# A change to a kernel

A Trainium2 kernel in Tile for eight cores. Each change is traced through the code before it is run; then its result is given, and at the end why.

## The inputs

From the reference program:

~~~python
kernel_name = 'mk_xattn_ffn_d1_seqx_r8_c1fb85'
~~~

The reference program's inputs, by name, type and shape, before any split over the cores:

~~~text
x: bfloat16 [32, 64, 128]
ctx_768: bfloat16 [32, 64, 96]
L0_xattn_Wq: bfloat16 [128, 128]
L0_xattn_Wk: bfloat16 [128, 96]
L0_xattn_Wv: bfloat16 [128, 96]
L0_xattn_Wo: bfloat16 [128, 128]
L0_ffn_Wr: bfloat16 [128, 8]
L0_ffn_W1: bfloat16 [8, 128, 512]
L0_ffn_b1: bfloat16 [8, 512]
L0_ffn_W2: bfloat16 [8, 512, 128]
L0_ffn_b2: bfloat16 [8, 128]
~~~

## The kernel

This version passes the check below.

~~~python
import numpy as np
import ml_dtypes
import concourse.bass as bass
from concourse import mybir
BF = mybir.dt.bfloat16
F16 = mybir.dt.float16
F32 = mybir.dt.float32
I32 = mybir.dt.int32
ALU = mybir.AluOpType
ACTF = mybir.ActivationFunctionType
AX = mybir.AxisListType
ET = mybir.EngineType
ROWS = ("core_a", "core_b", "hbm")
E, F, D, H, DK, CAP = 8, 512, 128, 16, 8, 64
SLOTS = E * CAP
STEP = 128
SCALE = float(DK) ** -0.5
SAFE = 1e25
def input_shard_spec():
    return {"x": (ROWS, None, None), "ctx_768": (ROWS, None, None)}
def _consts():
    upper = np.triu(np.ones((128, 128)), 1)
    base = np.tile(np.arange(8) * STEP, (128, 1))
    expand = np.zeros((128, SLOTS))
    for e in range(E):
        expand[e::32, e * CAP : (e + 1) * CAP] = 1
    root = (128 * 1e-5) ** 0.5
    eps = np.full((128, 1), float(ml_dtypes.bfloat16(root / 128)))
    eps[0] += root - eps.sum()
    return np.concatenate([upper, base, expand, eps], 1).astype(ml_dtypes.bfloat16)
def _scalars():
    p = np.arange(128)
    mask = np.stack([(p % 32 // 8 == j) for j in range(4)], 1)
    key = np.stack([STEP * (2 * ch + p // 64) + p % 64 for ch in range(4)], 1)
    e = np.arange(8)
    weight = np.tile(np.concatenate([STEP * e, STEP * (7 - e)]), (128, 1))
    misc = np.stack([p < 64, p >= 64, 64 + p % 64, STEP * p], 1)
    return np.concatenate([mask, key, weight, misc], 1).astype(np.float32)
def kernel(tc, ins, outs):
    nc = tc.nc
    x, ctx, out = ins["x"], ins["ctx_768"], outs[0]
    Wq, Wk, Wv, Wo = (ins["L0_xattn_W" + n] for n in "qkvo")
    Wr, W1, b1, W2, b2 = (ins["L0_ffn_" + n] for n in ("Wr", "W1", "b1", "W2", "b2"))
    V, A, T, G = nc.vector, nc.scalar, nc.tensor, nc.gpsimd
    cst_d = nc.inline_tensor(_consts(), name="cst")
    cf_d = nc.inline_tensor(_scalars(), name="cf")
    with (
        tc.sbuf_pool(name="sb", bufs=1) as sb,
        tc.psum_pool(name="ps", bufs=1) as ps,
        tc.manual_schedule(engines={ET.PE, ET.Activation, ET.DVE, ET.Pool}),
    ):
        def S(shape, dt=BF, name=None):
            return sb.tile(shape, dt, name=name, tag=name)
        banks = [ps.tile([128, 512], F32, name=f"bank{i}", tag=f"bank{i}") for i in range(8)]
        def P(bank, off, shape, name=None):
            n = int(np.prod(shape[1:]))
            v = banks[bank][0 : shape[0], off // 4 : off // 4 + n]
            dims = "abcd"[: len(shape) - 1]
            if len(shape) > 2:
                v = v.rearrange(f"p ({' '.join(dims)}) -> p {' '.join(dims)}", **dict(zip(dims, shape[1:])))
            return v
        def transpose(dst, src, rows=None):
            T.matmul(dst, lhsT=src, rhs=eye[:], start=True, stop=True)
        nc.scalar.preload_act_table_set("natural_log_exp_and_others")
        ct = S([128, 2, 96], BF, "ct")
        eye = S([128, 128], BF, "eye")
        G.memset(eye[:], 0.0)
        G.affine_select(out=eye[:], in_=eye[:], compare_op=ALU.not_equal, fill=1.0, base=0, pattern=[[-1, 128]],
                        channel_multiplier=1)
        xt = S([128, 2, 128], BF, "xt")
        nc.sync.dma_start(out=xt[:], in_=x[:, :, :].flatten_outer_dims().rearrange("(p t) d -> p t d", p=128))
        nc.sync.dma_start(out=ct[:], in_=ctx[:, :, :].flatten_outer_dims().rearrange("(p t) d -> p t d", p=128))
        wq, wk, wv, wo = S([128, 128], BF, "wq"), S([128, 96], BF, "wk"), S([128, 96], BF, "wv"), S([128, 128], BF, "wo")
        wr = S([128, 8], BF, "wr")
        for t, w in ((wk, Wk), (wq, Wq), (wv, Wv), (wo, Wo), (wr, Wr)):
            nc.sync.dma_start(out=t[:], in_=w[:, :])
        w1 = S([128, E, F], BF, "w1")
        nc.sync.dma_start(out=w1[:], in_=W1[:, :, :].rearrange("e d f -> d e f"))
        b1t = S([128, F], BF, "b1t")
        for c in range(4):
            nc.sync.dma_start(out=b1t[32 * c : 32 * c + 8, :], in_=b1[:, :])
        b2t = S([40, D], BF, "b2t")
        for c in range(2):
            nc.sync.dma_start(out=b2t[32 * c : 32 * c + 8, :], in_=b2[:, :])
        w2 = S([128, E, 4, D], BF, "w2")
        nc.sync.dma_start(out=w2[:], in_=W2[:, :, :].rearrange("e (p c) d -> p e c d", c=4))
        cf = S([128, 28], F32, "cf")
        G.dma_start(out=cf[:], in_=cf_d[:, :])
        cst = S([128, 128 + 8 + SLOTS + 1], BF, "cst")
        G.dma_start(out=cst[:], in_=cst_d[:, :])
        epsc = cst[:, 136 + SLOTS : 137 + SLOTS]
        upper, base, expand = cst[:, 0:128], cst[:, 128:136], cst[:, 136 : 136 + SLOTS]
        mask, slotid, weight, misc = cf[:, 0:4], cf[:, 4:8], cf[:, 8:24], cf[:, 24:28]
        iota = S([128, E, CAP], F16, "iota")
        G.iota(iota[:], pattern=[[STEP, E], [1, CAP]], base=0, channel_multiplier=0, allow_small_or_imprecise_dtypes=True)
        ones = S([128, 128], BF, "ones")
        V.memset(ones[:], 1.0)
        eps = S([128, 1], F32, "eps")
        V.memset(eps[:], 1e-5)
        vaug = S([128, 2, H, 2, 9], BF, "vaug")
        V.memset(vaug[:], 0.0)
        for b2_ in range(2):
            V.memset(vaug[64 * b2_ : 64 * b2_ + 64, :, :, b2_, 8:9], 1.0)
        ic = S([128, 2, 128], BF, "ic")
        V.tensor_scalar(out=ic[:, 1], in0=eye[:], scalar1=-1.0 / 128, scalar2=None, op0=ALU.add)
        V.tensor_copy(out=ic[:, 0], in_=eye[:])
        cen = ic[:, 1]
        every = S([128, 8, 2, 128], BF, "every")
        mine = S([128, 2, 128], BF, "mine")
        def warm(n, bank, cols=64, off=0):
            for _ in range(n):
                T.matmul(banks[bank][:, off : off + cols], lhsT=ones[:], rhs=ones[:, 0:cols], start=True, stop=True)
        def warm64(n, bank, cols=128, off=256):
            for _ in range(n):
                for k in range(2):
                    T.matmul(banks[bank][64 * k : 64 * k + 64, off : off + cols], lhsT=ones[:, 0:64], rhs=ones[:, 0:cols],
                             start=True, stop=True, tile_position=(0, 64 * k))
        xTp, cTp = P(0, 0, [128, 2, 128]), P(1, 0, [96, 2, 128])
        wkTp, wqTp, wvTp = P(2, 0, [96, 128]), P(3, 0, [128, 128]), P(7, 1024, [96, 128])
        xcp, kp, qp, rbc, vp = P(0, 0, [128, 2, 128]), P(4, 0, [128, 256]), P(5, 0, [128, 256]), P(6, 0, [128, 256]), P(7, 0, [128, 2, 128])
        sp = [P(g, 0, [128, 2, 4, 64]) for g in range(4)]
        xT = S([128, 2, 128], BF, "xT")
        xc = S([128, 4, 2, 32], BF, "xc")
        cT = S([96, 4, 2, 32], BF, "cT")
        wqT, wkT, wvT = S([128, 128], BF, "wqT"), S([96, 128], BF, "wkT"), S([96, 128], BF, "wvT")
        kT = S([128, 256], BF, "kT")
        km = S([128, 4, 256], BF, "km")
        rb = S([128, 256], BF, "rb")
        qT = S([128, 256], BF, "qT")
        st = S([128, 2, 6], F32, "st")
        mv = S([128, 2, 2], F32, "mv")
        rstd = S([128, 2], F32, "rstd")
        rstd16 = S([128, 2], BF, "rstd16")
        PT = S([128, 4, 2, 4, 64], BF, "PT")
        warm(33, 7)
        for t in range(2):
            V.bn_stats(out=st[:, t, :], in_=xt[:, t, :])
            transpose(xTp[:, t, :], xt[:, t, :])
        for t in range(2):
            V.bn_aggr(out=mv[:, t, :], in_=st[:, t, :])
        A.copy(out=xT[:], in_=xTp[:])
        warm(4, 7)
        for t in range(2):
            transpose(cTp[:, t, :], ct[:, t, :])
        A.activation(out=rstd[:], in_=mv[:, :, 1], func=ACTF.Ln, bias=eps[:])
        A.activation(out=rstd16[:], in_=rstd[:], func=ACTF.Exp, scale=-0.5)
        A.copy(out=cT[:], in_=cTp[:].rearrange("d t (b q) -> d b t q", b=4))
        warm(1, 7)
        transpose(wkTp[:], wk[:])
        T.matmul(xcp[:].rearrange("d t k -> d (t k)"), lhsT=cen, rhs=xT[:].rearrange("d t k -> d (t k)"), start=True, stop=True)
        V.tensor_copy(out=wkT[:], in_=wkTp[:])
        transpose(wqTp[:], wq[:])
        A.copy(out=xc[:], in_=xcp[:].rearrange("d t (b q) -> d b t q", b=4))
        V.tensor_copy(out=wqT[:], in_=wqTp[:])
        for t in range(2):
            T.matmul(rbc[:].rearrange("d (b t q) -> d t b q", b=4, t=2)[:, t], lhsT=rstd16[:, t : t + 1].to_broadcast([128, 128]),
                     rhs=eye[:].rearrange("k (b q) -> k b q", b=4), start=True, stop=True)
        V.tensor_copy(out=rb[:], in_=rbc[:])
        T.matmul(kp[:], lhsT=wkT[:], rhs=cT[:].rearrange("d b t q -> d (b t q)"), start=True, stop=True)
        warm(1, 7)
        T.matmul(qp[:], lhsT=wqT[:], rhs=xc[:].rearrange("d b t q -> d (b t q)"), start=True, stop=True)
        transpose(wvTp[:], wv[:])
        A.copy(out=kT[:], in_=kp[:])
        V.tensor_tensor(out=qT[:], in0=qp[:], in1=rb[:], op=ALU.mult)
        A.activation(out=km[:, 2, :], in_=kp[:], func=ACTF.Copy, scale=mask[:, 2:3])
        G.tensor_tensor(out=km[:, 3, :], in0=kT[:], in1=mask[:, 3:4].to_broadcast([128, 256]), op=ALU.mult)
        for j in range(2):
            V.tensor_scalar(out=km[:, j, :], in0=kT[:], scalar1=mask[:, j : j + 1], scalar2=None, op0=ALU.mult)
        A.copy(out=wvT[:], in_=wvTp[:])
        warm(11, 0)
        slots = S([128, 4, 256], F16, "slots")
        for k in range(2):
            G.iota(slots[64 * k : 64 * k + 64], pattern=[[2 * STEP, 4], [0, 256]], base=k * STEP, channel_multiplier=1,
                   allow_small_or_imprecise_dtypes=True)
        eye16 = S([128, 128], F16, "eye16")
        G.tensor_copy(out=eye16[:], in_=eye[:])
        for j in (2, 0, 3, 1):
            for bp in range(2):
                for b2_ in range(2):
                    cs = slice(128 * bp + 64 * b2_, 128 * bp + 64 * b2_ + 64)
                    for g in range(4):
                        r = slice(32 * g, 32 * g + 32)
                        T.matmul(sp[g][64 * b2_ : 64 * b2_ + 64, bp, j], lhsT=km[r, j, cs], rhs=qT[r, cs],
                                 start=True, stop=True, tile_position=(32 * g, 64 * b2_))
        for p in range(2):
            T.matmul(vp[:, p, :], lhsT=cT[:, 2 * p : 2 * p + 2].rearrange("d b t q -> d (b t q)"), rhs=wvT[:],
                     start=True, stop=True)
        for g in range(4):
            A.activation(out=PT[:, g], in_=sp[g], func=ACTF.Exp, scale=SCALE)
        for b2_ in range(2):
            r = slice(64 * b2_, 64 * b2_ + 64)
            V.tensor_copy(out=vaug[r, :, :, b2_, 0:8], in_=vp[r].rearrange("k b (h d) -> k b h d", h=H))
        warm64(4, 5)
        woP, rp, wop = P(6, 0, [128, 256]), P(6, 1024, [128, 8]), P(7, 0, [128, 8])
        T.matmul(woP[:], lhsT=wo[:], rhs=ic[:].rearrange("k a o -> k (a o)"), start=True, stop=True)
        T.matmul(rp, lhsT=cen, rhs=wr[:], start=True, stop=True)
        wrh = S([128, 2, 8], BF, "wrh")
        V.tensor_copy(out=wrh[:, 0, :], in_=rp)
        V.tensor_tensor(out=wrh[:, 1, :], in0=rp, in1=wrh[:, 0, :], op=ALU.subtract)
        wox = S([128, 256], BF, "wox")
        V.tensor_copy(out=wox[:], in_=woP[:])
        wowr = S([128, 8], BF, "wowr")
        po = [P(b, 0, [128, n, 2, 9]) for b, n in ((4, 8), (5, 4), (6, 4))]
        oTp = [P(2 + i, 0, [128, 128]) for i in range(2)]
        o = S([128, 2, H, 8], BF, "o")
        rden = S([128, H, 2], F32, "rden")
        cum, lg = P(7, 0, [128, 2, 8]), P(0, 0, [128, 2, 8])
        x1c = [P(1, 0, [128, 129]), P(4, 0, [128, 129])]
        def acc(out, lhsT, rhs, start, stop=False, pos=None):
            kw = {} if pos is None else {"tile_position": pos}
            T.matmul(out, lhsT=lhsT, rhs=rhs, start=start, stop=stop, skip_group_check=True, **kw)
        def o_transpose(hh):
            for b2_ in range(2):
                T.matmul(oTp[b2_][64 * hh : 64 * hh + 64], lhsT=o[:, b2_, 8 * hh : 8 * hh + 8].rearrange("q h d -> q (h d)"),
                         rhs=eye[:], start=True, stop=True, tile_position=(0, 64 * hh))
        def pv(g):
            p = po[max(0, g - 1)]
            for j in range(4):
                h = 4 * g + j
                for bp in range(2):
                    T.matmul(p[64 * bp : 64 * bp + 64, h % (8 if g < 2 else 4)].rearrange("q b d -> q (b d)"), lhsT=PT[:, g, bp, j, :],
                             rhs=vaug[:, bp, h].rearrange("k b d -> k (b d)"), start=True, stop=True,
                             tile_position=(0, 64 * bp))
        def normalise(h0, h1):
            hs, p = slice(h0, h1), po[max(0, h0 // 4 - 1)]
            V.reciprocal(out=rden[:, hs], in_=p[:, :, :, 8])
            V.tensor_tensor(out=o[:, :, hs].rearrange("q b h d -> q h b d"), in0=p[:, :, :, 0:8],
                            in1=rden[:, hs].unsqueeze(3).to_broadcast([128, h1 - h0, 2, 8]), op=ALU.mult)
        pv(0)
        pv(1)
        normalise(0, 8)
        warm64(7, 5)
        pv(2)
        normalise(8, 12)
        T.matmul(wop, lhsT=wo[:], rhs=wrh[:, 0, :], start=True, stop=False)
        T.matmul(wop, lhsT=wo[:], rhs=wrh[:, 1, :], start=False, stop=True)
        pv(3)
        normalise(12, 16)
        V.tensor_copy(out=wowr[:], in_=wop)
        o_transpose(0)
        warm64(10, 2)
        o_transpose(1)
        for t in range(2):
            acc(lg[:, t, :], xT[:, t, :], wrh[:, 0, :], t == 0)
            acc(lg[:, t, :], xT[:, t, :], wrh[:, 1, :], False)
        for t in range(2):
            acc(x1c[t][:, 0:128], xT[:, t, :], ic[:, 1], True)
            acc(x1c[t][:, 128:129], ones[:], epsc, False)
            acc(cum[:, t, :], eye[:], base, t == 0)
        bad = S([128, 32], BF, "bad")
        rok = S([128, 2, 32], F32, "rok")
        rd = rden[:].rearrange("p h b -> p (h b)")
        G.tensor_scalar(out=rok[:, 0], in0=rd, scalar1=1.0 / SAFE, scalar2=-512.0, op0=ALU.is_ge, op1=ALU.mult)
        G.tensor_scalar(out=rok[:, 1], in0=rd, scalar1=SAFE, scalar2=None, op0=ALU.is_le)
        G.tensor_tensor(out=rok[:, 0], in0=rok[:, 0], in1=rok[:, 1], op=ALU.mult)
        G.tensor_scalar(out=bad[:, 0:32], in0=rok[:, 0], scalar1=512.0, scalar2=None, op0=ALU.add)
        oT = S([128, 2, 2, 2, 32], BF, "oT")
        def o_evac():
            for b2_, cp in ((0, A.copy), (1, V.tensor_copy)):
                cp(out=oT[:, :, :, b2_, :].rearrange("i t b q -> i b t q"),
                   in_=oTp[b2_].rearrange("i (b t q) -> i b t q", b=2, t=2))
        o_evac()
        def oTt(t):
            return oT[:, t].rearrange("i b c q -> i (b c q)")
        for t in range(2):
            acc(lg[:, t, :], oTt(t), wowr[:], False, True)
        for t in range(2):
            acc(x1c[t][:, 0:128], oTt(t), wox[:, 128:256], False, True)
        yp = P(6, 0, [128, 2, 128])
        for t in range(2):
            acc(yp[:, t], xT[:, t, :], ic[:, 0], t == 0)
            acc(yp[:, t], oTt(t), wox[:, 0:128], False)
        warm(8, 5, 128, 256)
        mx = S([128, 2], F32, "mx")
        V.tensor_reduce(out=mx[:], in_=lg[:], axis=AX.X, op=ALU.max)
        oh = S([128, 2, 8], BF, "oh")
        V.tensor_tensor(out=oh[:], in0=lg[:], in1=mx[:].unsqueeze(2).to_broadcast([128, 2, 8]), op=ALU.is_equal)
        cnt = P(6, 1024, [128, 8])
        for t in range(2):
            acc(cnt, ones[:], oh[:, t, :], False, t == 1)
        acc(P(6, 1056, [128, 32]), ones[:], bad[:], False, True)
        acc(cum[:, 0, :], upper, oh[:, 0, :], False, True)
        acc(cum[:, 1, :], ones[:], oh[:, 0, :], False)
        acc(cum[:, 1, :], upper, oh[:, 1, :], False, True)
        dlt = S([128, 2, 8], F32, "dlt")
        V.tensor_tensor(out=dlt[:], in0=lg[:], in1=mx[:].unsqueeze(2).to_broadcast([128, 2, 8]), op=ALU.subtract)
        ssq = S([128, 2], F32, "ssq")
        sqs = S([128, 2, 129], BF, "sqs")
        xl = S([128, 2, 128], BF, "xl")
        key = S([128, 2], F32, "key")
        scr = S([128, 2, 8], F32, "scr")
        rstd2 = S([128, 2], F32, "rstd2")
        for t in range(2):
            A.activation(out=sqs[:, t], in_=x1c[t], func=ACTF.Square, scale=128.0 ** -0.5, accum_out=ssq[:, t : t + 1])
        A.activation(out=rstd2[:], in_=ssq[:], func=ACTF.Ln)
        A.activation(out=rstd2[:], in_=rstd2[:], func=ACTF.Exp, scale=-0.5)
        for t in range(2):
            V.tensor_copy(out=xl[:, t], in_=x1c[t][:, 0:128])
        nc.scalar.preload_act_table_set("gelu_and_others")
        ovw = S([128, 2, 8], F32, "ovw")
        ovi = S([128, 2], I32, "ovi")
        vb = S([128, 2], F32, "vb")
        same = S([128, 1], F32, "same")
        def rank(t):
            V.scalar_tensor_tensor(out=scr[:, t], in0=cum[:, t], scalar=1.0, in1=oh[:, t], op0=ALU.mult, op1=ALU.mult,
                                   accum_out=key[:, t : t + 1])
        V.scalar_tensor_tensor(out=ovw[:], in0=cnt.unsqueeze(1).to_broadcast([128, 2, 8]), scalar=float(CAP),
                               in1=weight.rearrange("p (k e) -> p k e", k=2), op0=ALU.is_gt, op1=ALU.mult)
        rank(0)
        rank(1)
        V.tensor_reduce(out=ovi[:], in_=ovw[:], axis=AX.X, op=ALU.max)
        w1o, w2o = S([128, 2, F], BF, "w1o"), S([128, 2, 4, D], BF, "w2o")
        _, eid = nc.values_load_multi_w_load_instructions(ovi[0:1, 0:2], engines=[ET.SP], min_val=0, max_val=7 * STEP,
                                                          skip_runtime_bounds_check_because="a maximum of weights 0..7*STEP")
        row = [eid[0], 7 * STEP - eid[1]]
        for k in range(2):
            nc.sync.dma_start(out=w1o[:, k, :], in_=W1[:, :, :].rearrange("e d f -> (e d) f")[bass.ds(row[k], 128), :])
        for k in range(2):
            nc.sync.dma_start(out=w2o[:, k].rearrange("p c d -> p (c d)"),
                              in_=W2[:, :, :].rearrange("e (p c) d -> (e p) (c d)", c=4)[bass.ds(row[k], 128), :])
        pm = S([128, 2, SLOTS], BF, "pm")
        cut = [slice(0, 320), slice(320, 512)]
        gp = [P(4, 0, [128, 320]), P(5, 0, [128, 192])]
        xs = S([128, SLOTS], BF, "xs")
        h = S([128, 4, SLOTS], BF, "h")
        b1v = b1t[:].rearrange("e (p c) -> e c p", c=4)
        w1v = w1[:].rearrange("d e (p c) -> d e c p", c=4)
        hp = [P(c, 0, [128, SLOTS]) for c in range(4)]
        for c in range(4):
            T.matmul(hp[c], lhsT=b1v[32 * c : 32 * c + 8, c, :], rhs=expand[32 * c : 32 * c + 8, :], start=True, stop=False,
                     tile_position=(32 * c, 0))
        warm(4, 5, 128, 256)
        keyp = P(7, 1024, [128, 2, 128])
        key16 = S([128, 2], F16, "key16")
        G.tensor_copy(out=key16[:], in_=key[:])
        for t in range(2):
            acc(keyp[:, t], key16[:, t : t + 1].to_broadcast([128, 128]), eye16[:], False, True)
        ind = S([8, 2], BF, "ind")
        expo = S([8, 128], BF, "expo")
        dio = S([128, 2, CAP], F16, "dio")
        pmo = S([128, 2, 2, CAP], BF, "pmo")
        keyo = S([128, 1], F32, "keyo")
        keyt = S([128, 2], F32, "keyt")
        th = S([128, 2, 8], F32, "th")
        t1 = S([128, 2, 8], F32, "t1")
        sm = S([128, 2], F32, "sm")
        keyb = S([128, 2, 128], F16, "keyb")
        for t in range(2):
            V.tensor_scalar(out=pm[:, t, :], in0=iota[:].rearrange("p e s -> p (e s)"), scalar1=key[:, t : t + 1],
                            scalar2=rstd2[:, t : t + 1], op0=ALU.is_equal, op1=ALU.mult)
            for i in range(2):
                T.matmul(gp[i], lhsT=xl[:, t, :], rhs=pm[:, t, cut[i]], start=(t == 0), stop=(t == 1))
        vd = S([128, 2], F32, "vd")
        hpo = P(7, 0, [128, 4, 128])
        V.tensor_copy(out=keyb[:], in_=keyp)
        G.tensor_copy(out=vb[:, 0:1], in_=ovi[:, 0:1])
        G.tensor_scalar(out=vb[:, 1:2], in0=ovi[:, 1:2], scalar1=-1.0, scalar2=float(7 * STEP), op0=ALU.mult, op1=ALU.add)
        G.tensor_scalar(out=ind[:], in0=vb[0:8], scalar1=misc[0:8, 3:4], scalar2=None, op0=ALU.is_equal)
        G.tensor_copy(out=expo[:].rearrange("p (k s) -> p k s", k=2), in_=ind[:].unsqueeze(2).to_broadcast([8, 2, CAP]))
        G.tensor_tensor(out=dlt[:], in0=dlt[:], in1=rstd2[:].unsqueeze(2).to_broadcast([128, 2, 8]), op=ALU.mult)
        V.scalar_tensor_tensor(out=dio[:], in0=iota[:, 0:1, :].to_broadcast([128, 2, CAP]), scalar=float(CAP),
                               in1=vb[:].unsqueeze(2).to_broadcast([128, 2, CAP]), op0=ALU.add, op1=ALU.add)
        for c in range(4):
            acc(hpo[:, c, :], b1v[0:8, c, :], expo[0:8], c == 0)
        A.copy(out=xs[:, cut[0]], in_=gp[0])
        V.tensor_copy(out=xs[:, cut[1]], in_=gp[1])
        A.activation(out=th[:], in_=dlt[:], func=ACTF.Tanh, scale=0.5)
        G.tensor_scalar(out=same[:], in0=vb[:, 0:1], scalar1=vb[:, 1:2], scalar2=4096.0, op0=ALU.is_equal, op1=ALU.mult)
        G.tensor_copy(out=vd[:, 0:1], in_=vb[:, 0:1])
        G.tensor_tensor(out=vd[:, 1:2], in0=same[:], in1=vb[:, 1:2], op=ALU.add)
        G.tensor_scalar(out=t1[:], in0=th[:], scalar1=-1.0, scalar2=1.0, op0=ALU.mult, op1=ALU.add)
        G.tensor_tensor(out=keyt[:], in0=misc[:, 0:2], in1=vd[:], op=ALU.mult)
        for t in range(2):
            V.tensor_scalar(out=pmo[:, t], in0=dio[:], scalar1=key[:, t : t + 1], scalar2=rstd2[:, t : t + 1],
                            op0=ALU.is_equal, op1=ALU.mult)
        def up(c):
            for e in range(E):
                T.matmul(hp[c][:, e * CAP : (e + 1) * CAP], lhsT=w1v[:, e, c, :], rhs=xs[:, e * CAP : (e + 1) * CAP],
                         start=False, stop=(e == E - 1))
            A.activation(out=h[:, c, :], in_=hp[c], func=ACTF.Gelu)
        gpo = P(6, 1536, [128, 128])
        xso = S([128, 128], BF, "xso")
        up(0)
        up(1)
        for t in range(2):
            acc(gpo, xl[:, t, :], pmo[:, t].rearrange("p k s -> p (k s)"), False, t == 1)
        up(2)
        up(3)
        V.reciprocal(out=t1[:], in_=t1[:])
        V.tensor_reduce(out=sm[:], in_=t1[:], axis=AX.X, op=ALU.add)
        V.tensor_copy(out=xso[:], in_=gpo)
        pmT = S([128, 5, 2, 128], BF, "pmT")
        V.tensor_tensor(out=pmT[:, 0:4].rearrange("p c t k -> p c (t k)"),
                        in0=keyb[:].rearrange("p t k -> p (t k)").unsqueeze(1).to_broadcast([128, 4, 256]), in1=slots[:],
                        op=ALU.is_equal)
        G.tensor_scalar(out=sm[:], in0=sm[:], scalar1=2.0, scalar2=-8.0, op0=ALU.mult, op1=ALU.add)
        G.tensor_tensor(out=sm[:], in0=sm[:], in1=rstd2[:], op=ALU.mult)
        G.tensor_tensor(out=keyo[:], in0=keyt[:, 0:1], in1=keyt[:, 1:2], op=ALU.add)
        G.tensor_tensor(out=keyo[:], in0=keyo[:], in1=misc[:, 2:3], op=ALU.add)
        psc = S([128, 2], BF, "psc")
        with nc.allow_low_precision("bf16 matmul operand"):
            V.reciprocal(out=psc[:], in_=sm[:])
        V.tensor_scalar(out=pmT[:, 4], in0=keyb[:], scalar1=keyo[:], scalar2=None, op0=ALU.is_equal)
        c4, s4 = S([1, 40], F32, "c4"), S([1, 2], F32, "s4")
        flag = S([1, 1], I32, "flag")
        row = P(6, 1024, [1, 40])
        op = [P(4 + i, 0, [128, 2, 128]) for i in range(2)]
        os_ = S([128, 5, 128], BF, "os_")
        for ch in (0, 2, 1, 3):
            i = 32 * (ch // 2)
            r = slice(i, i + 8)
            acc(op[ch // 2][:, ch % 2, :], expand[r, 128 * ch : 128 * ch + 128], b2t[r], ch % 2 == 0, pos=(i, 0))
        def down(c, i):
            for ch in (2 * i, 2 * i + 1):
                for k in range(2):
                    e = 2 * ch + k
                    acc(op[ch // 2][64 * k : 64 * k + 64, ch % 2, :], h[:, c, e * CAP : (e + 1) * CAP], w2[:, e, c, :],
                        False, c == 3, (0, 64 * k))
        def unsort(ch):
            for t in range(2):
                acc(yp[:, t], pmT[:, ch, t, :], os_[:, ch, :], False, ch == 4)
        opo, psp = P(1, 0, [128, 128]), P(1, 512, [128, 5])
        ho = S([128, 4, 128], BF, "ho")
        psl = S([128, 5], F32, "psl")
        def up_ov():
            for c in range(4):
                for k in range(2):
                    acc(hpo[:, c, CAP * k : CAP * k + CAP], w1o[:, k, :].rearrange("d (p c) -> d c p", c=4)[:, c, :],
                        xso[:, CAP * k : CAP * k + CAP], False, True)
            A.activation(out=ho[:], in_=hpo, func=ACTF.Gelu)
        for c in range(4):
            for k in range(2):
                acc(hpo[:, c, CAP * k : CAP * k + CAP], w1o[:, k, :].rearrange("d (p c) -> d c p", c=4)[:, c, :],
                    xso[:, CAP * k : CAP * k + CAP], False, True)
        A.activation(out=ho[:], in_=hpo, func=ACTF.Gelu)
        acc(opo, expo[0:8], b2t[0:8], True)
        for ch in range(5):
            for t in range(2):
                lhsT = pmo[:, t].rearrange("p k s -> p (k s)") if ch == 4 else pm[:, t, 128 * ch : 128 * ch + 128]
                acc(psp[:, ch : ch + 1], lhsT, psc[:, t : t + 1], False, t == 1)
        V.tensor_copy(out=psl[:], in_=psp)
        V.tensor_reduce(out=s4[:, 1:2], in_=cnt[0:1], axis=AX.X, op=ALU.add)
        V.tensor_scalar(out=c4[:], in0=row, scalar1=2.0 * CAP, scalar2=4.0, op0=ALU.is_gt, op1=ALU.mult)
        V.scalar_tensor_tensor(out=c4[:], in0=row, scalar=float(CAP), in1=c4[:], op0=ALU.is_gt, op1=ALU.add,
                               accum_out=s4[:, 0:1])
        V.tensor_scalar(out=s4[:, 1:2], in0=s4[:, 1:2], scalar1=256.0, scalar2=None, op0=ALU.is_gt)
        V.scalar_tensor_tensor(out=flag[:], in0=s4[:, 0:1], scalar=3.0, in1=s4[:, 1:2], op0=ALU.is_ge, op1=ALU.max)
        for i in range(2):
            for c in range(4):
                down(c, i)
            if i == 0:
                V.tensor_tensor(out=os_[:, 0:2], in0=op[0], in1=psl[:, 0:2].unsqueeze(2).to_broadcast([128, 2, 128]), op=ALU.mult)
        A.activation(out=os_[:, 2], in_=op[1][:, 0], func=ACTF.Copy, scale=psl[:, 2:3])
        A.activation(out=os_[:, 3], in_=op[1][:, 1], func=ACTF.Copy, scale=psl[:, 3:4])
        for c in range(4):
            for k in range(2):
                acc(opo[64 * k : 64 * k + 64, :], ho[:, c, CAP * k : CAP * k + CAP], w2o[:, k, c, :], False, c == 3, (0, 64 * k))
        V.tensor_scalar(out=os_[:, 4], in0=opo, scalar1=psl[:, 4:5], scalar2=None, op0=ALU.mult)
        for ch in range(5):
            unsort(ch)
        slow = nc.values_load(flag[0:1, 0:1], engines=[ET.PE, ET.Activation, ET.DVE], min_val=0, max_val=1,
                              skip_runtime_bounds_check_because="a comparison")
        A.copy(out=mine[:], in_=yp)
        with tc.If(slow, preferred_fallthrough_block=False):
            Pq = S([128, 4, 2, 4, 64], BF, "Pq")
            sS = S([128, 2, 4, 64], F32, "sS")
            smx = S([128, 2, 4], F32, "smx")
            for g in range(4):
                r = slice(32 * g, 32 * g + 32)
                for j in range(4):
                    for bp in range(2):
                        for b2_ in range(2):
                            cs = slice(128 * bp + 64 * b2_, 128 * bp + 64 * b2_ + 64)
                            T.matmul(sp[g][64 * b2_ : 64 * b2_ + 64, bp, j], lhsT=qT[r, cs], rhs=km[r, j, cs],
                                     start=True, stop=True, tile_position=(32 * g, 64 * b2_))
                V.tensor_reduce(out=smx[:], in_=sp[g], axis=AX.X, op=ALU.max)
                V.tensor_tensor(out=sS[:], in0=sp[g], in1=smx[:].unsqueeze(3).to_broadcast([128, 2, 4, 64]), op=ALU.subtract)
                A.activation(out=Pq[:, g], in_=sS[:], func=ACTF.Exp, scale=SCALE)
                for j in range(4):
                    for bp in range(2):
                        for b2_ in range(2):
                            r = slice(64 * b2_, 64 * b2_ + 64)
                            T.matmul(sp[g][r, bp, j], lhsT=Pq[r, g, bp, j], rhs=eye[r, r], start=True, stop=True,
                                     tile_position=(64 * b2_, 64 * b2_))
                V.tensor_copy(out=PT[:, g], in_=sp[g])
            for g in range(4):
                pv(g)
            normalise(0, 8)
            normalise(8, 12)
            normalise(12, 16)
            for hh in range(2):
                o_transpose(hh)
            o_evac()
            for t in range(2):
                acc(lg[:, t, :], xT[:, t, :], wrh[:, 0, :], t == 0)
                acc(lg[:, t, :], xT[:, t, :], wrh[:, 1, :], False)
                acc(lg[:, t, :], oTt(t), wowr[:], False, True)
                acc(x1c[t][:, 0:128], xT[:, t, :], ic[:, 1], True)
                acc(x1c[t][:, 0:128], oTt(t), wox[:, 128:256], False, True)
            V.tensor_reduce(out=mx[:], in_=lg[:], axis=AX.X, op=ALU.max)
            first = S([128, 2, 8], F32, "first")
            fmx = S([128, 2], F32, "fmx")
            mx8 = mx[:].unsqueeze(2).to_broadcast([128, 2, 8])
            V.tensor_tensor(out=first[:], in0=lg[:], in1=mx8, op=ALU.is_equal)
            V.tensor_tensor(out=dlt[:], in0=lg[:], in1=mx8, op=ALU.subtract)
            V.scalar_tensor_tensor(out=first[:], in0=weight[:, 8:16].unsqueeze(1).to_broadcast([128, 2, 8]), scalar=1.0,
                                   in1=first[:], op0=ALU.add, op1=ALU.mult)
            V.tensor_reduce(out=fmx[:], in_=first[:], axis=AX.X, op=ALU.max)
            V.tensor_tensor(out=first[:], in0=first[:], in1=fmx[:].unsqueeze(2).to_broadcast([128, 2, 8]), op=ALU.is_equal)
            for t in range(2):
                A.activation(out=sqs[:, t, 0:128], in_=x1c[t][:, 0:128], func=ACTF.Square, accum_out=ssq[:, t : t + 1])
            A.activation(out=rstd2[:], in_=ssq[:], func=ACTF.Ln, scale=1.0 / 128, bias=eps[:])
            A.activation(out=rstd2[:], in_=rstd2[:], func=ACTF.Exp, scale=-0.5)
            for t in range(2):
                V.tensor_scalar(out=xl[:, t], in0=x1c[t][:, 0:128], scalar1=rstd2[:, t : t + 1], scalar2=None, op0=ALU.mult)
                A.activation(out=th[:, t], in_=dlt[:, t], func=ACTF.Exp, scale=rstd2[:, t : t + 1],
                             accum_out=sm[:, t : t + 1])
            V.reciprocal(out=sm[:], in_=sm[:])
            V.tensor_tensor(out=first[:], in0=first[:], in1=sm[:].unsqueeze(2).to_broadcast([128, 2, 8]), op=ALU.mult)
            xnp, x1p = P(5, 0, [128, 2, 128]), P(7, 0, [128, 2, 128])
            xnT = S([128, 2, 128], BF, "xnT")
            res = S([128, 2, 128], F32, "res")
            hs_ = S([128, 4, 256], BF, "hs_")
            for t in range(2):
                transpose(xnp[:, t, :], xl[:, t, :])
                acc(x1p[:, t, :], xT[:, t, :], ic[:, 0], t == 0)
                acc(x1p[:, t, :], oTt(t), wox[:, 0:128], False, True)
            V.tensor_copy(out=xnT[:], in_=xnp)
            V.tensor_copy(out=res[:], in_=x1p)
            for e in range(E):
                sel = expand[0:8, e * CAP : e * CAP + 1]
                for c in range(4):
                    T.matmul(hp[c][:, 0:256], lhsT=b1v[0:8, c, :], rhs=sel.to_broadcast([8, 256]), start=True, stop=False)
                    T.matmul(hp[c][:, 0:256], lhsT=w1v[:, e, c, :], rhs=xnT[:].rearrange("d t k -> d (t k)"), start=False,
                             stop=True)
                    A.activation(out=hs_[:, c], in_=hp[c][:, 0:256], func=ACTF.Gelu)
                for t in range(2):
                    T.matmul(op[t][:, 0], lhsT=sel.to_broadcast([8, 128]), rhs=b2t[0:8], start=True, stop=False)
                    for c in range(4):
                        T.matmul(op[t][:, 0], lhsT=hs_[:, c, 128 * t : 128 * t + 128], rhs=w2[:, e, c, :], start=False,
                                 stop=(c == 3))
                    V.scalar_tensor_tensor(out=res[:, t], in0=op[t][:, 0], scalar=first[:, t, e : e + 1], in1=res[:, t],
                                           op0=ALU.mult, op1=ALU.add)
            A.copy(out=mine[:], in_=res[:])
        ovw_ = out[:, :, :].flatten_outer_dims().rearrange("(r p t) d -> p r t d", r=8, p=128)
        pieces = [slice(0, 24), slice(24, 64), slice(64, 104), slice(104, 128)]
        with tc.collective(replica_groups=[list(range(8))], shared_outs=[every[:]], sems=4) as cc:
            for i, r in enumerate(pieces):
                cc.remote_dma_broadcast_einops(every[r], mine[r], remote_sem=cc.sems[i], repeat="R p t f -> S p R t f")
            for i, r in enumerate(pieces):
                cc.wait_inc(cc.sems[i], 16, acquire=[every[r]])
                nc.sync.dma_start(out=ovw_[r], in_=every[r])
~~~

## The check

Each version is built for the chip and then run in the instruction-level simulator with its race detector on. The run must end, and the outputs must be finite and agree with the reference within bounds. A version can fail by a data race, a semaphore race, a deadlock, NaN or inf, wrong values, a read of memory that it has not written, or a refusal by the build. The simulator fills memory that was never written with NaN and refuses most reads of bytes that still belong to an earlier tile. Tile gives a tile its slot at its first write; tiles of one tag take their slots in the order in which the code first writes them, while other ready work may be reordered; a deadlock over slots is found when the kernel is built.

## Change 1, to the kernel above

~~~diff
--- before.py
+++ after.py
@@ -168,10 +168,6 @@
             V.tensor_scalar(out=km[:, j, :], in0=kT[:], scalar1=mask[:, j : j + 1], scalar2=None, op0=ALU.mult)
         A.copy(out=wvT[:], in_=wvTp[:])
         warm(11, 0)
-        slots = S([128, 4, 256], F16, "slots")
-        for k in range(2):
-            G.iota(slots[64 * k : 64 * k + 64], pattern=[[2 * STEP, 4], [0, 256]], base=k * STEP, channel_multiplier=1,
-                   allow_small_or_imprecise_dtypes=True)
         eye16 = S([128, 128], F16, "eye16")
         G.tensor_copy(out=eye16[:], in_=eye[:])
         for j in (2, 0, 3, 1):
@@ -333,6 +329,7 @@
         keyp = P(7, 1024, [128, 2, 128])
         key16 = S([128, 2], F16, "key16")
         G.tensor_copy(out=key16[:], in_=key[:])
+        G.tensor_tensor(out=dlt[:], in0=dlt[:], in1=rstd2[:].unsqueeze(2).to_broadcast([128, 2, 8]), op=ALU.mult)
         for t in range(2):
             acc(keyp[:, t], key16[:, t : t + 1].to_broadcast([128, 128]), eye16[:], False, True)
         ind = S([8, 2], BF, "ind")
@@ -356,19 +353,18 @@
         G.tensor_copy(out=vb[:, 0:1], in_=ovi[:, 0:1])
         G.tensor_scalar(out=vb[:, 1:2], in0=ovi[:, 1:2], scalar1=-1.0, scalar2=float(7 * STEP), op0=ALU.mult, op1=ALU.add)
         G.tensor_scalar(out=ind[:], in0=vb[0:8], scalar1=misc[0:8, 3:4], scalar2=None, op0=ALU.is_equal)
+        G.tensor_scalar(out=t1[:], in0=th[:], scalar1=-1.0, scalar2=1.0, op0=ALU.mult, op1=ALU.add)
         G.tensor_copy(out=expo[:].rearrange("p (k s) -> p k s", k=2), in_=ind[:].unsqueeze(2).to_broadcast([8, 2, CAP]))
-        G.tensor_tensor(out=dlt[:], in0=dlt[:], in1=rstd2[:].unsqueeze(2).to_broadcast([128, 2, 8]), op=ALU.mult)
         V.scalar_tensor_tensor(out=dio[:], in0=iota[:, 0:1, :].to_broadcast([128, 2, CAP]), scalar=float(CAP),
                                in1=vb[:].unsqueeze(2).to_broadcast([128, 2, CAP]), op0=ALU.add, op1=ALU.add)
         for c in range(4):
             acc(hpo[:, c, :], b1v[0:8, c, :], expo[0:8], c == 0)
+        A.activation(out=th[:], in_=dlt[:], func=ACTF.Tanh, scale=0.5)
         A.copy(out=xs[:, cut[0]], in_=gp[0])
         V.tensor_copy(out=xs[:, cut[1]], in_=gp[1])
-        A.activation(out=th[:], in_=dlt[:], func=ACTF.Tanh, scale=0.5)
         G.tensor_scalar(out=same[:], in0=vb[:, 0:1], scalar1=vb[:, 1:2], scalar2=4096.0, op0=ALU.is_equal, op1=ALU.mult)
         G.tensor_copy(out=vd[:, 0:1], in_=vb[:, 0:1])
         G.tensor_tensor(out=vd[:, 1:2], in0=same[:], in1=vb[:, 1:2], op=ALU.add)
-        G.tensor_scalar(out=t1[:], in0=th[:], scalar1=-1.0, scalar2=1.0, op0=ALU.mult, op1=ALU.add)
         G.tensor_tensor(out=keyt[:], in0=misc[:, 0:2], in1=vd[:], op=ALU.mult)
         for t in range(2):
             V.tensor_scalar(out=pmo[:, t], in0=dio[:], scalar1=key[:, t : t + 1], scalar2=rstd2[:, t : t + 1],
@@ -388,19 +384,20 @@
         up(3)
         V.reciprocal(out=t1[:], in_=t1[:])
         V.tensor_reduce(out=sm[:], in_=t1[:], axis=AX.X, op=ALU.add)
+        V.tensor_scalar(out=sm[:], in0=sm[:], scalar1=2.0, scalar2=-8.0, op0=ALU.mult, op1=ALU.add)
+        pmx = S([128, 2], BF, "pmx")
+        with nc.allow_low_precision("bf16 matmul operand"):
+            V.reciprocal(out=pmx[:], in_=sm[:])
         V.tensor_copy(out=xso[:], in_=gpo)
-        pmT = S([128, 5, 2, 128], BF, "pmT")
-        V.tensor_tensor(out=pmT[:, 0:4].rearrange("p c t k -> p c (t k)"),
-                        in0=keyb[:].rearrange("p t k -> p (t k)").unsqueeze(1).to_broadcast([128, 4, 256]), in1=slots[:],
-                        op=ALU.is_equal)
-        G.tensor_scalar(out=sm[:], in0=sm[:], scalar1=2.0, scalar2=-8.0, op0=ALU.mult, op1=ALU.add)
-        G.tensor_tensor(out=sm[:], in0=sm[:], in1=rstd2[:], op=ALU.mult)
         G.tensor_tensor(out=keyo[:], in0=keyt[:, 0:1], in1=keyt[:, 1:2], op=ALU.add)
         G.tensor_tensor(out=keyo[:], in0=keyo[:], in1=misc[:, 2:3], op=ALU.add)
-        psc = S([128, 2], BF, "psc")
-        with nc.allow_low_precision("bf16 matmul operand"):
-            V.reciprocal(out=psc[:], in_=sm[:])
-        V.tensor_scalar(out=pmT[:, 4], in0=keyb[:], scalar1=keyo[:], scalar2=None, op0=ALU.is_equal)
+        pb = P(0, 0, [128, 2, 128])
+        pmT = S([128, 5, 2, 128], BF, "pmT")
+        for t in range(2):
+            T.matmul(pb[:, t], lhsT=pmx[:, t : t + 1].to_broadcast([128, 128]), rhs=eye[:], start=True, stop=True)
+        for ch in range(5):
+            V.scalar_tensor_tensor(out=pmT[:, ch], in0=keyb[:], scalar=keyo[:] if ch == 4 else slotid[:, ch : ch + 1], in1=pb,
+                                   op0=ALU.is_equal, op1=ALU.mult)
         c4, s4 = S([1, 40], F32, "c4"), S([1, 2], F32, "s4")
         flag = S([1, 1], I32, "flag")
         row = P(6, 1024, [1, 40])
@@ -419,43 +416,29 @@
         def unsort(ch):
             for t in range(2):
                 acc(yp[:, t], pmT[:, ch, t, :], os_[:, ch, :], False, ch == 4)
-        opo, psp = P(1, 0, [128, 128]), P(1, 512, [128, 5])
+        opo = P(1, 0, [128, 128])
         ho = S([128, 4, 128], BF, "ho")
-        psl = S([128, 5], F32, "psl")
-        def up_ov():
-            for c in range(4):
-                for k in range(2):
-                    acc(hpo[:, c, CAP * k : CAP * k + CAP], w1o[:, k, :].rearrange("d (p c) -> d c p", c=4)[:, c, :],
-                        xso[:, CAP * k : CAP * k + CAP], False, True)
-            A.activation(out=ho[:], in_=hpo, func=ACTF.Gelu)
         for c in range(4):
             for k in range(2):
                 acc(hpo[:, c, CAP * k : CAP * k + CAP], w1o[:, k, :].rearrange("d (p c) -> d c p", c=4)[:, c, :],
                     xso[:, CAP * k : CAP * k + CAP], False, True)
         A.activation(out=ho[:], in_=hpo, func=ACTF.Gelu)
         acc(opo, expo[0:8], b2t[0:8], True)
-        for ch in range(5):
-            for t in range(2):
-                lhsT = pmo[:, t].rearrange("p k s -> p (k s)") if ch == 4 else pm[:, t, 128 * ch : 128 * ch + 128]
-                acc(psp[:, ch : ch + 1], lhsT, psc[:, t : t + 1], False, t == 1)
-        V.tensor_copy(out=psl[:], in_=psp)
         V.tensor_reduce(out=s4[:, 1:2], in_=cnt[0:1], axis=AX.X, op=ALU.add)
         V.tensor_scalar(out=c4[:], in0=row, scalar1=2.0 * CAP, scalar2=4.0, op0=ALU.is_gt, op1=ALU.mult)
         V.scalar_tensor_tensor(out=c4[:], in0=row, scalar=float(CAP), in1=c4[:], op0=ALU.is_gt, op1=ALU.add,
                                accum_out=s4[:, 0:1])
         V.tensor_scalar(out=s4[:, 1:2], in0=s4[:, 1:2], scalar1=256.0, scalar2=None, op0=ALU.is_gt)
         V.scalar_tensor_tensor(out=flag[:], in0=s4[:, 0:1], scalar=3.0, in1=s4[:, 1:2], op0=ALU.is_ge, op1=ALU.max)
-        for i in range(2):
-            for c in range(4):
+        for c in range(4):
+            for i in range(2):
                 down(c, i)
-            if i == 0:
-                V.tensor_tensor(out=os_[:, 0:2], in0=op[0], in1=psl[:, 0:2].unsqueeze(2).to_broadcast([128, 2, 128]), op=ALU.mult)
-        A.activation(out=os_[:, 2], in_=op[1][:, 0], func=ACTF.Copy, scale=psl[:, 2:3])
-        A.activation(out=os_[:, 3], in_=op[1][:, 1], func=ACTF.Copy, scale=psl[:, 3:4])
+        A.copy(out=os_[:, 0:2], in_=op[0])
         for c in range(4):
             for k in range(2):
                 acc(opo[64 * k : 64 * k + 64, :], ho[:, c, CAP * k : CAP * k + CAP], w2o[:, k, c, :], False, c == 3, (0, 64 * k))
-        V.tensor_scalar(out=os_[:, 4], in0=opo, scalar1=psl[:, 4:5], scalar2=None, op0=ALU.mult)
+        V.tensor_copy(out=os_[:, 2:4], in_=op[1])
+        A.copy(out=os_[:, 4], in_=opo)
         for ch in range(5):
             unsort(ch)
         slow = nc.values_load(flag[0:1, 0:1], engines=[ET.PE, ET.Activation, ET.DVE], min_val=0, max_val=1,
~~~

### Trace

1. The diff, hunk by hunk.
 - Hunk 1 removes the tile `slots` and its two `G.iota` writes.
 - Hunk 2 moves the `dlt` by `rstd2` product (Pool) up, to just after `key16`.
 - Hunk 3 moves the Pool line that makes `t1` from `th` up, to just after `ind`. It drops the old `dlt` line and moves the `Tanh` activation ahead of the `xs` copies.
 - Hunk 4 puts the `sm` affine on Vector, replaces `psc` with `pmx` (BF, [128,2]), and adds `pb` in bank 0 with two matmuls. It builds `pmT` from five `scalar_tensor_tensor` calls, four that use `slotid` and, for `ch == 4`, one that uses `keyo`.
 - Hunk 5 drops `psp`, `psl` and the unused `up_ov`. It turns the `down` loops to `c` outer and `i` inner, and makes the three `os_` evacuations plain copies.

2. Hunk 1: does anything still read `slots`? Its only reader was the `V.tensor_tensor` with `in1=slots[:]`, and hunk 4 removes that. `slotid` is `cf[:, 4:8]`, filled by `G.dma_start(out=cf[:], in_=cf_d[:, :])`. Column `ch` holds `STEP * (2 * ch + p // 64) + p % 64`: for ch 0 and p 0 it is 0, for ch 1 and p 70 it is 128·3+6 = 390, and for ch 3 and p 127 it is 128·7+63 = 959. The old iota gave 256·ch + 128·k + p%64, which is the same set of numbers. The removal closes.

3. Hunk 2: who writes `dlt` and `rstd2` before the moved product? `V.tensor_tensor(out=dlt[:], in0=lg[:], ...)` stands far above, and the two activations that write `rstd2` (Ln, then Exp) stand before the gelu table preload. Both precede the new place in the code, so Tile records the read-after-write edges to Pool. All operands are SBUF, which Pool may read. This closes.

4. Hunk 3: who writes `th` before its first read? The tile is made by `th = S([128, 2, 8], F32, "th")`, with the tag "th" and no initial write. The lines then stand in this order:
 - `G.tensor_scalar(out=ind[:], in0=vb[0:8], ...)`
 - `G.tensor_scalar(out=t1[:], in0=th[:], scalar1=-1.0, scalar2=1.0, ...)`
 - the `expo` copy, `dio`, and the four `acc(hpo...)` calls
 - `A.activation(out=th[:], in_=dlt[:], func=ACTF.Tanh, scale=0.5)`

 The read of `th` stands before its write.

5. Could an earlier line write `th`? A search by name finds two writers: this `Tanh`, and `A.activation(out=th[:, t], in_=dlt[:, t], func=ACTF.Exp, ...)` inside `with tc.If(slow, ...)`. The second is later still. `th` is a tag of its own in a pool with `bufs=1`, and no loop runs around this code, so no previous trip can have left a value. No writer precedes the read.

6. Could the scheduler put `Tanh` first? Dependencies follow the order in which accesses are traced: with the read first, the pair makes a write-after-read edge, so `Tanh` waits for the Pool read. The block is also under `tc.manual_schedule(...)` over Pool and Activation. No read-after-write edge can arise from this order, and a semaphore generated for the pair would hold the bad order in place. It is no race, since the two accesses are ordered.

7. What does the read meet? Tile gives `th` its slot at its first write, and at the Pool line none has happened. The bytes read are 2·8·4 = 64 per partition on 128 partitions, all unwritten under that name. Either the access is refused as a read of a tile without written bytes, or the memory holds the NaN fill. With NaN the rest follows: `t1` = 1 − NaN, then its reciprocal, `sm`, `pmx`, `pb`, `pmT`, `yp`, `mine`, and all outputs. The origin in each case is the read of memory never written.

8. Hunk 4: is the new scale algebra right, apart from `th`? With t1 = 1 − tanh(d/2), 2/t1 − 1 is exp(d), so 2·Σ(1/t1) − 8 over eight experts is Σ exp(d). `pmx` is the reciprocal of that. `pb[m, n]` = Σ_k pmx[k]·eye[k, n] = pmx[n], the gate of token n on every partition. `pmT` is then the one-hot times the gate, and the old `psl` factor leaves `os_`. The old factor cancelled `rstd2`, held in `pm` and in `psc`; the new form never brings it in. The values would agree.

9. Bank 0 for `pb`: `hp[0]` also lies there, and its Gelu read `A.activation(out=h[:, 0, :], in_=hp[0], ...)` precedes the `pb` matmuls in the code. Both are views of the one tile `bank0`, so the write waits for that read. The two `start=True` matmuls share the bank: t = 1 clears the written bits but, as the Trainium skill's PSUM page says, not the data, and neither half is accumulated onto, so t = 0 keeps its columns 0–127. Vector reads one PSUM tensor (`pb`) and one SBUF tensor (`keyb`), within the rule that at most one input is from PSUM. `pmx` is written under `allow_low_precision`.

10. Hunk 5: the `down` order becomes c = 0 with i = 0 and 1, through c = 3 with i = 0 and 1. `op[0]` is in bank 4 and `op[1]` in bank 5. Their bits were opened by the bias matmuls with start at even `ch`, and every `down` passes `start=False`, so interleaving two banks harms no group. Each of the copies from `op[0]`, `op[1]` and `opo` stands after its last accumulation. `opo` opens bank 1 after the Gelu of `hp[1]`. All five `os_` slots are written (0:2, 2:4, 4) before `unsort` reads them.

11. Weighing. Everything but the `th` move closes. The read of `th` is unconditional, on the main path, on all eight cores, and certain under any schedule that respects traced order. The NaN that would follow is its consequence, and a build refusal is possible only if the builder itself rejects the read. The forecast is a failure by a read of memory never written.

Verdict before the run: it reads memory that it has not written, or goes out of bounds (chance of passing: 3 in 100).

### Result

The version read memory that it had not written, or went out of bounds.

~~~text
concourse.bass_interp.WorkerFailure: Worker process crashed during simulation: 1 (exit code 1), 2 (exit code 1), 3 (exit code 1), 4 (exit code 1), 5 (exit code 1), 6 (exit code 1), 7 (exit code 1), 8 (exit code 1)
Worker 1 raised RuntimeError: Attempt to read data for sbuf tensor th_529 (id: 76) accessed memory that's uninitialized
(The other workers' errors are in this exception's `raised`, and on stderr.)
~~~

## Trying a fix

Steps 4 and 5 found this fault: the message's uninitialized SBUF tensor `th_529` is `th`, read by the moved `t1` line before `Tanh`. Worker 1 raised it; all eight workers crashed. Only the `t1` line must return below `Tanh`; the `dlt` and `Tanh` moves can stay.

~~~diff
--- before.py
+++ after.py
@@ -354,5 +354,4 @@
         G.tensor_scalar(out=vb[:, 1:2], in0=ovi[:, 1:2], scalar1=-1.0, scalar2=float(7 * STEP), op0=ALU.mult, op1=ALU.add)
         G.tensor_scalar(out=ind[:], in0=vb[0:8], scalar1=misc[0:8, 3:4], scalar2=None, op0=ALU.is_equal)
-        G.tensor_scalar(out=t1[:], in0=th[:], scalar1=-1.0, scalar2=1.0, op0=ALU.mult, op1=ALU.add)
         G.tensor_copy(out=expo[:].rearrange("p (k s) -> p k s", k=2), in_=ind[:].unsqueeze(2).to_broadcast([8, 2, CAP]))
         V.scalar_tensor_tensor(out=dio[:], in0=iota[:, 0:1, :].to_broadcast([128, 2, CAP]), scalar=float(CAP),
@@ -366,4 +365,5 @@
         G.tensor_copy(out=vd[:, 0:1], in_=vb[:, 0:1])
         G.tensor_tensor(out=vd[:, 1:2], in0=same[:], in1=vb[:, 1:2], op=ALU.add)
+        G.tensor_scalar(out=t1[:], in0=th[:], scalar1=-1.0, scalar2=1.0, op0=ALU.mult, op1=ALU.add)
         G.tensor_tensor(out=keyt[:], in0=misc[:, 0:2], in1=vd[:], op=ALU.mult)
         for t in range(2):
~~~

`th` is now written by `Tanh` before Pool reads it. The chain runs `dlt` on Pool, `Tanh` on Activation, `t1` on Pool, then the reciprocal on Vector, with no cycle. No tile or space is added. The remaining risk is a second fault in the new gate path, such as `pb` in bank 0 or the bf16 rounding of unscaled `os_`; both look sound by the code, so a pass is likely. Chance of passing: 92 in 100.

The patched version passed the check.

The pass confirms that the patched order gives `th` written bytes before Pool reads them, and that the rest of the change holds in the simulator; the patched version was not run on a chip. The patch cures the fault. It gives up only the early place of the `t1` line; the `dlt` and `Tanh` moves stay. Moving `Tanh` above the early `t1` line would be another place to mend.

## Why change 1 failed

The deciding rule, that a version fails by a read of memory that it has not written, comes from the stated check. Before the change `Tanh` stood above the `t1` line, so Pool's read waited for Activation's write.

A chip would be harmed too (not run): Pool would compute `t1` from whatever the SBUF bytes hold, and `pmx`, `pmT` and, where the `tc.If(slow, ...)` arm is not taken, the output would carry gates made from those bytes. The code settles that no producer in this run precedes the read; what the bytes hold on a chip it does not settle.

The trace in hindsight. The forecast before the run was right. Steps 4 to 6 decided it. Step 7 left two outcomes open, a refusal or a spread of NaN; the message settles it as a refused read in the simulator, on a program that had been built. Step 7 also says too much with "all outputs": where the `tc.If(slow, ...)` arm is taken, it writes `th`, `sm` and `mine` anew, so NaN from the early read would not reach the output there. Step 11's possible build refusal did not occur. The checks of steps 8, 9 and 10 on `pmx`, `pb` and the `down` order agree with the pass of the patched version, which differs from the failing one only in the place of the `t1` line, though that pass settles nothing about a chip.

To carry over. When a change moves a consumer or its producer, on whatever engines, check that the bytes each read takes are still written by a line above it in the code, because Tile's edges follow that order and will enforce a wrong one.
